# A change to a kernel

A Trainium2 kernel in raw Bass. Each change is traced through the code before it is run; then its result is given, and at the end why.

## The inputs

From the reference program:

~~~python
kernel_name = 'mk_adaln_ffn_d2_seqx_r8_21e392'
~~~

The reference program's inputs, by name, type and shape:

~~~text
x: float32 [128, 32, 512]
cond_128: float32 [128, 128]
fside_S_0: float32 [32]
L0_cond_weight: float32 [32, 8, 9]
L0_cond_c_weight: float32 [32, 128]
L0_ffn_W_base: float32 [512, 512]
L0_ffn_b_base: float32 [512]
L0_ffn_W_router: float32 [8, 512]
L0_ffn_A: float32 [8, 16, 512]
L0_ffn_B: float32 [8, 512, 16]
L1_cond_W0: float32 [128, 128]
L1_cond_b0: float32 [128]
L1_cond_W1: float32 [128, 128]
L1_cond_b1: float32 [128]
L1_cond_W2: float32 [128, 8]
L1_cond_b2: float32 [8]
L1_cond_weight: float32 [8, 32, 32, 1]
L1_cond_bias_k: float32 [8, 32]
L1_ffn_W_base: float32 [512, 512]
L1_ffn_b_base: float32 [512]
L1_ffn_W_router: float32 [8, 512]
L1_ffn_A: float32 [8, 16, 512]
L1_ffn_B: float32 [8, 512, 16]
~~~

## The kernel

This version passes the check below.

~~~python
import numpy as np
import concourse.bass as bass
from concourse import mybir
from contextlib import ExitStack
F32 = mybir.dt.float32
F32R = mybir.dt.float32r
U32 = mybir.dt.uint32
ALU = mybir.AluOpType
ACT = mybir.ActivationFunctionType
AX = mybir.AxisListType
P = 128
N, C, D = 128, 32, 512
SPT = P // C
TILES = N // SPT
TAPS, GROUPS = 9, 4
PH = 16
NB = D // PH
CG = C // GROUPS
REACH = PH // 2
WINDOWS = PH // REACH
XWIN = GROUPS * WINDOWS
QUART = 4
KT = D // P
assert NB * SPT == P and CG * PH == P and PH == QUART * KT
E, R = 8, 16
ER = E * R
AR = ER + E
SCALING = 2.0
LORA = SCALING / 2
ATT = 2 * N + 2 * E
FIRST_KS, LAST_KS = slice(0, 2), slice(2, 4)
HI, LO = 0, 1
DH = D // 2
OUT = slice(AR, AR + DH)
SPLITS = [(HI, HI), (HI, LO), (LO, HI)]
LAST = TILES - 1
LOOP_FROM = 3
UNROLL = 3
ROUNDS = (TILES - 2 - LOOP_FROM) // UNROLL - 1
assert LOOP_FROM + (ROUNDS + 1) * UNROLL == TILES - 2 and LOOP_FROM % UNROLL == 0
LINKS = [4, 5]
IOTA = slice(AR + DH, AR + DH + 2 * E)
EQUAL = slice(IOTA.stop, IOTA.stop + 2 * E)
WEIGHED = slice(EQUAL.stop, EQUAL.stop + 2 * E)
PACK = {"condT": N, "cw": C, "side": GROUPS, "W0": P, "W1": P, "W2": E, "b0": 1, "b1": 1,
        "b2": E, "ident": P, "iota": E, "own": SPT * E}
FIRST_PACK = N + C + GROUPS
def build(nc, d):
    ctx = ExitStack()
    with ctx:
        def sb(name, shape, dt=F32):
            return ctx.enter_context(nc.sbuf_tensor(name, shape, dt))
        def bank(name):
            return ctx.enter_context(nc.psum_tensor(name, [P, 512], F32))
        def sem(name):
            return ctx.enter_context(nc.semaphore(name))
        conv_w = sb("conv_w", [P, GROUPS, P // 2])
        wa_raw = [sb(f"wa_raw{y}", [P, KT, AR + DH]) for y in range(2)]
        wb_raw = [sb(f"wb_raw{y}", [P, KT, DH]) for y in range(2)]
        lb_raw = [sb(f"lb_raw{y}", [P, D]) for y in range(2)]
        wa = [sb(f"wa{y}", [P, 2, KT, AR + DH], F32R) for y in range(2)]
        wb = [sb(f"wb{y}", [P, 2, KT, DH], F32R) for y in range(2)]
        lb_w = [sb(f"lb_w{y}", [P, 2, D], F32R) for y in range(2)]
        bias = [sb(f"bias{y}", [P, D]) for y in range(2)]
        pack = sb("pack", [P, sum(PACK.values())])
        at = dict(zip(PACK, np.cumsum([0, *PACK.values()])))
        condT, cw_sb, side_sb, w0_sb, w1_sb, w2_sb, b0_sb, b1_sb, b2_sb, ident, iota, own = (
            pack[:, int(at[k]):int(at[k]) + n] for k, n in PACK.items())
        cw_wide = sb("cw_wide", [P, GROUPS * P])
        conv_bias = sb("conv_bias", [P, TILES, SPT * GROUPS])
        hid = sb("hid", [P, 2, N])
        att_m = sb("att_m", [P, SPT, E])
        att_mT = sb("att_mT", [SPT * E, N])
        kern_sb = sb("kern_sb", [SPT * E, C * C])
        bk_sb = sb("bk_sb", [SPT * E, P])
        mix_nat = sb("mix_nat", [P, C * C])
        mix = sb("mix", [P, N, C])
        mix_bias = sb("mix_bias", [P, TILES])
        ones = sb("ones", [P, P])
        k_sums = sb("k_sums", [P, 2, AR + D])
        k_sum = sb("k_sum", [P, AR + D])
        column_sums = sb("column_sums", [P, AR + D])
        x_win = [sb(f"x_win{n}", [P, XWIN, P]) for n in range(UNROLL)]
        x_tok = sb("x_tok", [P, D])
        xb = sb("xb", [P, D])
        y0 = sb("y0", [P, D])
        y_raw = [sb(f"y_raw{n}", [P, KT, P]) for n in range(UNROLL)]
        x1 = sb("x1", [P, D])
        passed = sb("passed", [P, D])
        base_bias = sb("base_bias", [P, D])
        x1b = sb("x1b", [P, D])
        x1b_last = sb("x1b_last", [P, D])
        zeros = sb("zeros", [P, D], F32R)
        yT = [[sb(f"yT{y}_{p}", [P, KT, P], F32R) for p in range(2)] for y in range(2)]
        res = sb("res", [P, D])
        res_last = sb("res_last", [P, D])
        top = [sb(f"top{y}", [P, 8]) for y in range(2)]
        top_i = [sb(f"top_i{y}", [P, 8], U32) for y in range(2)]
        half_top = [sb(f"half_top{y}", [P, 2]) for y in range(2)]
        wts = [sb(f"wts{y}", [P, 2]) for y in range(2)]
        gates = [sb(f"gates{y}", [P, E]) for y in range(2)]
        mark = sb("mark", [P, 1])
        hw = [sb(f"hw{y}", [P, ER]) for y in range(2)]
        hwT = [[sb(f"hwT{y}_{p}", [P, P], F32R) for p in range(2)] for y in range(2)]
        ps_conv = [bank(f"ps_conv{n}") for n in range(UNROLL)]
        ps_t0, ps_opening, ps_mix = ps_conv[1], ps_conv[2], bank("ps_mix")
        ps_out = [ctx.enter_context(nc.psum_tensor(f"ps_out{y}", [P, 2, 512], F32)) for y in range(2)]
        att = ps_opening[:, ATT:ATT + 4 * E].rearrange("p (a e) -> p a e", e=E)
        att_s = ps_opening[:, ATT + 4 * E:ATT + 4 * E + 4]
        ps_hwT = [ps_out[0][:, 1, 0:P], ps_out[1][:, 1, 0:P], ps_t0[:, 0:P]]
        l_wa, l_wb, l_lb, l_bias = ([sem(f"l_{n}{y}") for y in range(2)] for n in ("wa", "wb", "lb", "bias"))
        l_conv, l_pack, l_cond, l_kern = sem("l_conv"), sem("l_pack"), sem("l_cond"), sem("l_kern")
        x_opening = [sem(f"x_opening{t}") for t in range(LOOP_FROM + 2)]
        x_loaded, tok_loaded, stored = sem("x_loaded"), sem("tok_loaded"), sem("stored")
        wa_hi, wa_lo, wb_hi, wb_lo, lb_hi, lb_lo = (
            [sem(f"{n}{y}") for y in range(2)] for n in ("wa_hi", "wa_lo", "wb_hi", "wb_lo", "lb_hi", "lb_lo"))
        zeros_ready, ones_ready = sem("zeros_ready"), sem("ones_ready")
        cw_ready, cb_mm, cb_ready = sem("cw_ready"), sem("cb_mm"), sem("cb_ready")
        mlp_mm, mlp_act, mlp_dve = sem("mlp_mm"), sem("mlp_act"), sem("mlp_dve")
        mixk_mm, mixb_ready, mix_zero = sem("mixk_mm"), sem("mixb_ready"), sem("mix_zero")
        k_summed, sums_mm, sums_ready = sem("k_summed"), sem("sums_mm"), sem("sums_ready")
        mix_nat_ready, mix_stored, mix_loaded = sem("mix_nat_ready"), sem("mix_stored"), sem("mix_loaded")
        mix_first = sem("mix_first")
        names = ["xb", "conv", "y0", "yt", "x1", "x1b", "mix", "passed", "bb", "out"]
        s = {n: sem("s_" + n) for n in names}
        iota_ready = [sem("iota_ready0"), sem("iota_ready1")]
        for n in ["ar", "top", "half", "wts", "hw", "hwt", "hwh", "hwl", "yh", "yl", "base", "b", "route"]:
            s[n] = [sem(f"s_{n}{y}") for y in range(2)]
        last_half, bias_added = sem("last_half"), sem("bias_added")
        def need(eng, semaphore, value):
            if isinstance(value, int) and value <= 0:
                return
            eng.wait_ge(semaphore, value)
        def stages(eng, step):
            def at(t):
                step(t, t % UNROLL, lambda k: 0 <= t + k < TILES)
            for t in range(2, LOOP_FROM):
                at(t)
            with eng.Fori(0, ROUNDS) as i:
                t = i * UNROLL + LOOP_FROM
                for slot in range(UNROLL):
                    step(t + slot, slot, lambda k: True)
            for t in range(LOOP_FROM + ROUNDS * UNROLL, LAST):
                at(t)
        def turned(y, t):
            return ps_hwT[2] if isinstance(t, int) and t in (0, LAST) else ps_hwT[y]
        def out_banks(y, t):
            return ps_out[0] if isinstance(t, int) and t == LAST else ps_out[y]
        def features(y, t, part):
            return yT[0][part] if isinstance(t, int) and t == LAST else yT[y][part]
        def mixed():
            return ps_mix[:, :].rearrange("p (k t) -> p k t", t=P)
        def mixing(t):
            return mix[:, bass.ds(t * SPT, SPT), :].rearrange("p a b -> p (a b)")
        def mixing_half(q):
            return mix_nat[:, q * 512:(q + 1) * 512], (ps_mix[:, :], ps_out[1][:, 1, :])[q]
        block = ctx.enter_context(nc.Block())
        @block.sync
        def _(sp):
            def load_x(t, slot):
                need(sp, s["conv"], 2 * (t - UNROLL + 1))
                sp.dma_start(x_win[slot][:, :, :], d["x_win"][t]).then_inc(x_loaded, 16)
            def load_x_opening(t):
                need(sp, s["conv"], 2 * (t - UNROLL + 1))
                sp.dma_start(x_win[t % UNROLL][:, :, :], d["x_win"][t]).then_inc(x_opening[t], 16)
            def load_weights(y):
                sp.dma_start(wa_raw[y][:, :, :], d[f"wa{y}"]).then_inc(l_wa[y], 16)
                sp.dma_start(wb_raw[y][:, :, :], d[f"wb{y}"]).then_inc(l_wb[y], 16)
            def load_tok(t):
                need(sp, s["xb"], t)
                sp.dma_start(x_tok[:, :], d["x_tok"][t]).then_inc(tok_loaded, 16)
            sp.dma_start(pack[:, 0:FIRST_PACK], d["pack"][:, 0:FIRST_PACK]).then_inc(l_cond, 16)
            sp.dma_start(conv_w[:, :, :], d["conv_w"]).then_inc(l_conv, 16)
            load_x_opening(0)
            sp.dma_start(pack[:, FIRST_PACK:], d["pack"][:, FIRST_PACK:]).then_inc(l_pack, 16)
            sp.dma_start(wa_raw[0][:, :, :], d["wa0"]).then_inc(l_wa[0], 16)
            load_x_opening(1)
            sp.dma_start(kern_sb[:, :], d["kern"]).then_inc(l_kern, 16)
            sp.dma_start(bk_sb[:, :], d["bk"]).then_inc(l_kern, 16)
            sp.dma_start(lb_raw[0][:, :], d["lb0"]).then_inc(l_lb[0], 16)
            sp.dma_start(wb_raw[0][:, :, :], d["wb0"]).then_inc(l_wb[0], 16)
            load_tok(0)
            sp.dma_start(bias[0][:, :], d["bias0"]).then_inc(l_bias[0], 16)
            load_x_opening(2)
            sp.dma_start(wa_raw[1][:, :, :], d["wa1"]).then_inc(l_wa[1], 16)
            sp.dma_start(wb_raw[1][:, :, :], d["wb1"]).then_inc(l_wb[1], 16)
            load_x_opening(3)
            sp.wait_ge(mix_zero, 1)
            sp.wait_ge(mix_nat_ready, 2)
            for n in range(SPT):
                sp.dma_start(mix[n * C:(n + 1) * C, n, :],
                             mix_nat[n:n + 1, :].rearrange("p (i o) -> p i o", o=C)).then_inc(mix_first, 16)
            sp.dma_start(d["scratch"], mix_nat[:, :]).then_inc(mix_stored, 16)
            sp.dma_start(bias[1][:, :], d["bias1"]).then_inc(l_bias[1], 16)
            load_tok(1)
            sp.dma_start(lb_raw[1][:, :], d["lb1"]).then_inc(l_lb[1], 16)
            load_x_opening(4)
            sp.wait_ge(mix_stored, 16)
            for j in range(SPT):
                sp.dma_start(mix[j * C:(j + 1) * C, SPT + j::SPT, :],
                             d["scratch"][SPT + j::SPT, :].rearrange("t (i o) -> i t o", o=C)).then_inc(mix_loaded, 16)
            def store(t, result=res):
                sp.wait_ge(s["out"], t + 1)
                sp.dma_start(d["out"][t], result[:, :]).then_inc(stored, 16)
            def step(t, slot, has):
                load_tok(t + 1)
                if has(-2):
                    store(t - 2)
                if has(5):
                    load_x(t + 5, (slot + 5) % UNROLL)
            load_tok(2)
            for t in range(LOOP_FROM + 2, LOOP_FROM + 4):
                load_x(t, t % UNROLL)
            stages(sp, step)
            store(LAST - 2)
            store(LAST - 1)
            for half in range(2):
                sp.wait_ge(s["out"], LAST + 1 + half)
                sp.dma_start(d["out"][LAST][:, half * DH:(half + 1) * DH],
                             res_last[:, half * DH:(half + 1) * DH]).then_inc(stored, 16)
            sp.wait_ge(stored, 16 * (TILES + 1))
        @block.tensor
        def _(pe):
            mm = nc.tensor.matmul
            def convolve(slot, out):
                for g in range(GROUPS):
                    for window in range(WINDOWS):
                        rows = slice(window * REACH * CG, (window + 1) * REACH * CG)
                        last = mm(out[rows, :].rearrange("p (n g b) -> p n g b", g=GROUPS, b=NB)[:, :, g, :], conv_w[:, g, :],
                                  x_win[slot][:, g * WINDOWS + window, :].rearrange("p (n b) -> p n b", b=NB),
                                  start=True, stop=True, skip_group_check=True)
                        if g == GROUPS - 1:
                            last.then_inc(s["conv"], 1)
            def conv(t, of=0):
                if t == 0:
                    pe.wait_ge(l_conv, 16)
                if of == 0:
                    need(pe, s["y0"], t)
                else:
                    pe.wait_ge(sums_ready, 2)
                pe.wait_ge(x_opening[t], 16)
                convolve(t % UNROLL, ps_conv[of])
            def conv_three(t):
                pe.wait_ge(s["y0"], t)
                if isinstance(t, int) and t == LOOP_FROM + 2:
                    pe.wait_ge(sums_ready, 2)
                pe.wait_ge(x_loaded, 16 * (t - LOOP_FROM + 1))
                for n in range(UNROLL):
                    convolve((LOOP_FROM + 2 + n) % UNROLL, ps_conv[n])
            def first_product_0(ks):
                pe.wait_ge(l_wa[0], 16)
                pe.wait_ge(s["yt"], 1)
                for k in ks:
                    last = mm(ps_out[0][:, 0, 0:AR + DH], y_raw[0][:, k, :], wa_raw[0][:, k, :],
                              start=(k == 0), stop=(k == KT - 1), skip_group_check=True)
                if k == KT - 1:
                    last.then_inc(s["ar"][0], 1)
            def second_product_0(ks):
                pe.wait_ge(l_wb[0], 16)
                for k in ks:
                    last = mm(ps_out[0][:, 1, OUT], y_raw[0][:, k, :], wb_raw[0][:, k, :],
                              start=(k == 0), stop=False, skip_group_check=True)
                if k == KT - 1:
                    last.then_inc(s["base"][0], 1)
            def first_product(y, t, before_low=None):
                opens = isinstance(t, int) and t == 1 - y
                if opens:
                    pe.wait_ge(wa_hi[y], 2)
                    if y == 1:
                        pe.wait_ge(mix_nat_ready, 2)
                if not (y == 1 and isinstance(t, int) and t == LAST):
                    need(pe, s["x1"] if y == 0 else s["out"], t)
                pe.wait_ge(s["yh"][y], t + y)
                for n, (dp, wp) in enumerate(SPLITS):
                    if wp == LO and opens:
                        pe.wait_ge(wa_lo[y], 2)
                    if dp == LO:
                        if before_low:
                            before_low()
                        pe.wait_ge(s["yl"][y], t + y)
                    for k in range(KT):
                        last = mm(out_banks(y, t)[:, 0, 0:AR + DH], features(y, t, dp)[:, k, :], wa[y][:, wp, k, :],
                                  start=(n == 0 and k == 0), stop=(n == len(SPLITS) - 1 and k == KT - 1),
                                  skip_group_check=True)
                last.then_inc(s["ar"][y], 1)
            def second_product(y, t, before_low=None):
                if isinstance(t, int) and t == 1 - y:
                    pe.wait_ge(wb_hi[y], 1)
                    pe.wait_ge(wb_lo[y], 1)
                for n, (dp, wp) in enumerate(SPLITS):
                    if dp == LO and before_low:
                        before_low()
                    for k in range(KT):
                        last = mm(out_banks(y, t)[:, 1, OUT], features(y, t, dp)[:, k, :], wb[y][:, wp, k, :],
                                  start=(n == 0 and k == 0), stop=False, skip_group_check=True)
                last.then_inc(s["base"][y], 1)
            def turn_hw(y, t):
                pe.wait_ge(s["hw"][y], t + 1)
                if y == 1 and isinstance(t, int) and t == 0:
                    pe.wait_ge(sums_ready, 2)
                mm(turned(y, t), hw[y][:, :], ident, is_transpose=True,
                   start=isinstance(t, int) and t in (0, LAST), stop=True,
                   skip_group_check=True).then_inc(s["hwt"][y], 1)
            def b_product(y, t):
                if isinstance(t, int) and t == 0:
                    pe.wait_ge(lb_hi[y], 1)
                    pe.wait_ge(lb_lo[y], 1)
                pe.wait_ge(s["hwh"][y], t + 1)
                for half in range(2):
                    for n, (dp, wp) in enumerate(SPLITS):
                        if half == 0 and dp == LO:
                            pe.wait_ge(s["hwl"][y], t + 1)
                        last = mm(out_banks(y, t)[:, half, OUT], hwT[y][dp][:, :],
                                  lb_w[y][:, wp, half * DH:(half + 1) * DH],
                                  start=False, stop=(n == len(SPLITS) - 1), skip_group_check=True)
                    if half == 0 and y == 1 and isinstance(t, int) and t == LAST:
                        last.then_inc(last_half, 1)
                last.then_inc(s["b"][y], 1)
            def mix_product(t):
                need(pe, s["yl"][1], t)
                pe.wait_ge(s["x1"], t + 1)
                if isinstance(t, int) and t < 2:
                    pe.wait_ge(mix_first if t == 0 else mix_loaded, 16 * SPT)
                for k in range(KT):
                    last = mm(ps_mix[:, k * P:(k + 1) * P], x1[:, k * P:(k + 1) * P], mixing(t), start=True, stop=True)
                last.then_inc(s["mix"], 1)
            def keep_busy(count):
                pe.wait_ge(zeros_ready, 1)
                for _ in range(count):
                    mm(ps_out[0][:, 0, :], zeros[:, 0:P], zeros[:, :], start=True, stop=True)
            def biases_product(g):
                return mm(ps_t0[:, g * N:(g + 1) * N], cw_wide[:, g * P:(g + 1) * P], condT, start=True, stop=True)
            keep_busy(4)
            pe.wait_ge(l_cond, 16)
            pe.wait_ge(cw_ready, 1)
            for g in range(GROUPS):
                last = biases_product(g)
            last.then_inc(cb_mm, 1)
            def kernel_scores():
                pe.wait_ge(mlp_act, 2)
                mm(ps_opening[:, 2 * N:2 * N + E], hid[:, 1, :], w2_sb, start=True, stop=True).then_inc(mlp_mm, 1)
            def turn_probabilities():
                pe.wait_ge(mlp_dve, 9)
                nc.tensor.transpose(ps_opening[0:SPT * E, 0:N], att_m[:, :, :].rearrange("p a b -> p (a b)"),
                                    ident).then_inc(mlp_mm, 1)
            def mixing_biases():
                pe.wait_ge(mlp_dve, 10)
                pe.wait_ge(l_kern, 32)
                mm(ps_opening[:, N:2 * N], bk_sb[:, :], att_mT[:, :], start=True, stop=True).then_inc(mlp_mm, 1)
            def mixing_matrices(q):
                mm(mixing_half(q)[1], att_mT[:, :], kern_sb[:, q * 512:(q + 1) * 512],
                   start=True, stop=True).then_inc(mixk_mm, 1)
            def column_sums_product():
                pe.wait_ge(ones_ready, 1)
                pe.wait_ge(k_summed, 3)
                pe.wait_ge(mixb_ready, 1)
                mm(ps_t0[:, 0:AR + DH], ones[:, :], k_sum[:, 0:AR + DH], start=True, stop=True)
                mm(ps_opening[:, 0:DH], ones[:, :], k_sum[:, AR + DH:AR + D], start=True, stop=True).then_inc(sums_mm, 1)
            def step(t, slot, has):
                first_product(0, t)
                if has(-2):
                    turn_hw(1, t - 2)
                mix_product(t - 1)
                if has(-2):
                    b_product(1, t - 2)
                second_product(0, t)
                if isinstance(t, int) and t == 2:
                    conv(4, of=1)
                elif has(2) and slot == 0:
                    conv_three(t + 2)
                first_product(1, t - 1, before_low=lambda: turn_hw(0, t))
                b_product(0, t)
                second_product(1, t - 1)
            conv(0)
            pe.wait_ge(l_pack, 16)
            mm(ps_opening[:, 0:N], w0_sb, condT, start=True, stop=True).then_inc(mlp_mm, 1)
            keep_busy(2)
            pe.wait_ge(mlp_act, 1)
            mm(ps_opening[:, N:2 * N], w1_sb, hid[:, 0, :], start=True, stop=True).then_inc(mlp_mm, 1)
            keep_busy(1)
            first_product_0(range(0, 1))
            kernel_scores()
            first_product_0(range(1, KT))
            turn_probabilities()
            conv(1)
            mixing_biases()
            mixing_matrices(0)
            mixing_matrices(1)
            second_product_0(range(0, 2))
            pe.wait_ge(cb_ready, 1)
            turn_hw(0, 0)
            second_product_0(range(2, KT))
            b_product(0, 0)
            conv(2)
            first_product(0, 1)
            second_product(0, 1)
            mix_product(0)
            turn_hw(0, 1)
            conv(3)
            first_product(1, 0, before_low=column_sums_product)
            b_product(0, 1)
            second_product(1, 0)
            stages(pe, step)
            first_product(0, LAST)
            turn_hw(1, LAST - 2)
            mix_product(LAST - 1)
            b_product(1, LAST - 2)
            second_product(0, LAST, before_low=lambda: turn_hw(0, LAST))
            b_product(0, LAST)
            first_product(1, LAST - 1)
            mix_product(LAST)
            second_product(1, LAST - 1)
            first_product(1, LAST, before_low=lambda: turn_hw(1, LAST - 1))
            b_product(1, LAST - 1)
            second_product(1, LAST)
            turn_hw(1, LAST)
            b_product(1, LAST)
        @block.scalar
        def _(act):
            def copy(dst, src):
                return nc.scalar.activation(dst, src, ACT.Copy)
            def high_wa_part(y, ks):
                act.wait_ge(l_wa[y], 16)
                copy(wa[y][:, HI, ks, :], wa_raw[y][:, ks, :]).then_inc(wa_hi[y], 1)
            def high_wb(y):
                act.wait_ge(l_wb[y], 16)
                copy(wb[y][:, HI, :, :], wb_raw[y][:, :, :]).then_inc(wb_hi[y], 1)
            def high_lb(y):
                act.wait_ge(l_lb[y], 16)
                nc.scalar.activation(lb_w[y][:, HI, :], lb_raw[y][:, :], ACT.Copy, scale=LORA).then_inc(lb_hi[y], 1)
            def probabilities():
                act.wait_ge(mlp_dve, 3)
                nc.scalar.activation(att[:, 2, :], att[:, 1, :], ACT.Tanh).then_inc(mlp_act, 1)
            def weigh(y, t):
                act.wait_ge(s["top"][y], t + 1)
                nc.scalar.activation(half_top[y][:, :], top[y][:, 0:2], ACT.Copy, scale=0.5).then_inc(s["half"][y], 1)
                act.wait_ge(s["half"][y], t + 1)
                for k in range(2):
                    nc.scalar.activation(wts[y][:, k:k + 1], top[y][:, 1 - k:2 - k], ACT.Tanh, scale=-0.5,
                                         bias=half_top[y][:, k:k + 1]).then_inc(s["wts"][y], 1)
            def high_y(t, slot):
                act.wait_ge(s["yt"], t + 1)
                if not (isinstance(t, int) and t == 1):
                    act.wait_ge(s["base"][0], t)
                copy(yT[0][HI][:, :, :], y_raw[slot][:, :, :]).then_inc(s["yh"][0], 1)
            def save_sums():
                act.wait_ge(sums_mm, 1)
                copy(column_sums[:, 0:AR + DH], ps_t0[:, 0:AR + DH]).then_inc(sums_ready, 1)
                copy(column_sums[:, AR + DH:AR + D], ps_opening[:, 0:DH]).then_inc(sums_ready, 1)
            def pass_bias(t):
                if isinstance(t, int) and t == 0:
                    act.wait_ge(sums_ready, 2)
                    act.wait_ge(mixb_ready, 1)
                if isinstance(t, int) and t == 1:
                    act.wait_ge(s["x1b"], 1)
                else:
                    need(act, s["bb"], t)
                nc.scalar.activation(passed[:, :], column_sums[:, AR:AR + D], ACT.Copy,
                                     scale=mix_bias[:, bass.ds(t, 1)]).then_inc(s["passed"], 1)
            def turned_hw(y, t):
                act.wait_ge(s["hwt"][y], t + 1)
                need(act, s["b"][y], t)
                copy(hwT[y][HI][:, :], turned(y, t)).then_inc(s["hwh"][y], 1)
            def turned1(t):
                act.wait_ge(s["mix"], t + 1)
                if isinstance(t, int) and t == LAST:
                    act.wait_ge(s["base"][0], LAST + 1)
                else:
                    need(act, s["base"][1], t)
                copy(features(1, t, HI)[:, :, :], mixed()).then_inc(s["yh"][1], 1)
            def step(t, slot, has):
                if has(-2):
                    turned_hw(1, t - 2)
                weigh(0, t)
                turned1(t - 1)
                high_y(t + 1, (slot + 1) % UNROLL)
                turned_hw(0, t)
                weigh(1, t - 1)
                pass_bias(t)
            nc.scalar.preload_act_table(ACT.Gelu)
            act.wait_ge(l_cond, 16)
            copy(cw_wide[:, :].rearrange("p (g o c) -> p g o c", o=PH, c=CG),
                 cw_sb.rearrange("p (g c) -> p g c", c=CG).unsqueeze(2).to_broadcast([P, GROUPS, PH, CG])
                 ).then_inc(cw_ready, 1)
            act.wait_ge(l_pack, 16)
            act.wait_ge(mlp_mm, 1)
            nc.scalar.activation(hid[:, 0, :], ps_opening[:, 0:N], ACT.Gelu, bias=b0_sb).then_inc(mlp_act, 1)
            act.wait_ge(mlp_mm, 2)
            nc.scalar.activation(hid[:, 1, :], ps_opening[:, N:2 * N], ACT.Gelu, bias=b1_sb).then_inc(mlp_act, 1)
            probabilities()
            high_wa_part(0, FIRST_KS)
            high_wa_part(0, LAST_KS)
            weigh(0, 0)
            high_lb(0)
            high_wb(0)
            def mixing_copy(q):
                act.wait_ge(mixk_mm, q + 1)
                copy(*mixing_half(q)).then_inc(mix_nat_ready, 1)
            mixing_copy(0)
            mixing_copy(1)
            turned_hw(0, 0)
            high_y(1, 1)
            high_wa_part(1, FIRST_KS)
            high_wa_part(1, LAST_KS)
            high_wb(1)
            weigh(0, 1)
            turned1(0)
            turned_hw(0, 1)
            high_y(2, 2)
            save_sums()
            weigh(1, 0)
            pass_bias(0)
            high_lb(1)
            pass_bias(1)
            stages(act, step)
            turned_hw(1, LAST - 2)
            weigh(0, LAST)
            turned1(LAST - 1)
            turned_hw(0, LAST)
            pass_bias(LAST)
            weigh(1, LAST - 1)
            turned1(LAST)
            turned_hw(1, LAST - 1)
            weigh(1, LAST)
            turned_hw(1, LAST)
        @block.vector
        def _(dve):
            v = nc.vector
            def low(dst, src, hi):
                return v.tensor_tensor(dst, src, hi, ALU.subtract)
            def low_wa_part(y, ks, n):
                dve.wait_ge(wa_hi[y], n)
                low(wa[y][:, LO, ks, :], wa_raw[y][:, ks, :], wa[y][:, HI, ks, :].bitcast(F32)).then_inc(wa_lo[y], 1)
            def low_wb(y):
                dve.wait_ge(wb_hi[y], 1)
                low(wb[y][:, LO, :, :], wb_raw[y][:, :, :], wb[y][:, HI, :, :].bitcast(F32)).then_inc(wb_lo[y], 1)
            def low_lb(y):
                dve.wait_ge(lb_hi[y], 1)
                v.scalar_tensor_tensor(out=lb_w[y][:, LO, :], in0=lb_raw[y][:, :], scalar=LORA,
                                       in1=lb_w[y][:, HI, :].bitcast(F32), op0=ALU.mult,
                                       op1=ALU.subtract).then_inc(lb_lo[y], 1)
            v.memset(zeros[:, :].bitcast(F32), 0.0).then_inc(zeros_ready, 1)
            def biases():
                dve.wait_ge(l_cond, 16)
                dve.wait_ge(cb_mm, 1)
                v.tensor_tensor(conv_bias[:, :, :].rearrange("p t (n g) -> p g (t n)", g=GROUPS),
                                ps_t0[:, :].rearrange("p (g x) -> p g x", g=GROUPS),
                                side_sb.unsqueeze(2).to_broadcast([P, GROUPS, N]), ALU.add).then_inc(cb_ready, 1)
            def scores():
                dve.wait_ge(mlp_mm, 3)
                v.tensor_tensor(att[:, 0, :], ps_opening[:, 2 * N:2 * N + E], b2_sb, ALU.add).then_inc(mlp_dve, 1)
                dve.wait_ge(mlp_dve, 1)
                v.tensor_reduce(att_s[:, 0:1], att[:, 0, :], AX.X, ALU.max).then_inc(mlp_dve, 1)
                dve.wait_ge(mlp_dve, 2)
                v.tensor_scalar(att[:, 1, :], att[:, 0, :], att_s[:, 0:1], 0.5, ALU.subtract,
                                ALU.mult).then_inc(mlp_dve, 1)
            def probabilities():
                dve.wait_ge(mlp_act, 3)
                v.tensor_scalar(att[:, 1, :], att[:, 2, :], -1.0, 1.0, ALU.mult, ALU.add).then_inc(mlp_dve, 1)
                dve.wait_ge(mlp_dve, 4)
                v.reciprocal(att[:, 3, :], att[:, 1, :]).then_inc(mlp_dve, 1)
                dve.wait_ge(mlp_dve, 5)
                v.tensor_scalar(att[:, 0, :], att[:, 3, :], 2.0, -1.0, ALU.mult, ALU.add).then_inc(mlp_dve, 1)
                dve.wait_ge(mlp_dve, 6)
                v.tensor_reduce(att_s[:, 1:2], att[:, 0, :], AX.X, ALU.add).then_inc(mlp_dve, 1)
                dve.wait_ge(mlp_dve, 7)
                v.reciprocal(att_s[:, 2:3], att_s[:, 1:2]).then_inc(mlp_dve, 1)
                dve.wait_ge(mlp_dve, 8)
                v.scalar_tensor_tensor(out=att_m[:, :, :], in0=att[:, 0:1, :].to_broadcast([P, SPT, E]),
                                       scalar=att_s[:, 2:3], in1=own.rearrange("p (j e) -> p j e", e=E), op0=ALU.mult,
                                       op1=ALU.mult).then_inc(mlp_dve, 1)
            def turned_probabilities():
                dve.wait_ge(mlp_mm, 4)
                v.tensor_copy(att_mT[:, :], ps_opening[0:SPT * E, 0:N]).then_inc(mlp_dve, 1)
            def mixing_biases():
                dve.wait_ge(mlp_mm, 5)
                v.tensor_reduce(mix_bias[:, :], ps_opening[:, N:2 * N].rearrange("p (t j) -> p t j", j=SPT),
                                AX.X, ALU.add).then_inc(mixb_ready, 1)
            def pairs(y, t, columns):
                return out_banks(y, t)[:, 0, columns].rearrange("p (k e) -> p k e", e=E)
            def done(y, t, n):
                dve.wait_ge(s["route"][y], t * LINKS[y] + n)
            def held():
                v.memset(mark[:, :], 0.0)
            def add_mixing_bias(t, out, columns):
                return v.scalar_tensor_tensor(out=out[:, 0, columns], in0=column_sums[:, columns],
                                              scalar=mix_bias[:, bass.ds(t, 1)], in1=out[:, 0, columns],
                                              op0=ALU.mult, op1=ALU.add)
            def choose(y, t, between=None):
                def link(instruction):
                    instruction.then_inc(s["route"][y], 1)
                out = out_banks(y, t)
                logits = out[:, 0, ER:AR]
                if isinstance(t, int) and t == 0:
                    dve.wait_ge(s["ar"][y], 1)
                    if y == 1:
                        dve.wait_ge(sums_ready, 1)
                    v.tensor_copy(pairs(y, t, IOTA), iota.unsqueeze(1).to_broadcast([P, 2, E])).then_inc(iota_ready[y], 1)
                dve.wait_ge(s["ar"][y], t + 1)
                if y == 1:
                    columns = slice(ER, AR) if isinstance(t, int) and t == LAST else slice(0, AR)
                    link(add_mixing_bias(t, out, columns))
                    done(y, t, 1)
                held()
                v.max(top[y][:, :], logits).then_inc(s["top"][y], 1)
                if between:
                    between()
                dve.wait_ge(s["top"][y], t + 1)
                held()
                link(v.max_index(top_i[y][:, :], top[y][:, :], logits))
                done(y, t, y + 1)
                link(v.tensor_tensor(pairs(y, t, EQUAL), pairs(y, t, IOTA),
                                     top_i[y][:, 0:2].unsqueeze(2).to_broadcast([P, 2, E]), ALU.is_equal))
            def gate(y, t):
                def link(instruction):
                    instruction.then_inc(s["route"][y], 1)
                done(y, t, y + 2)
                dve.wait_ge(s["wts"][y], (t + 1) * 2)
                link(v.scalar_tensor_tensor(out=pairs(y, t, WEIGHED), in0=wts[y][:, :].unsqueeze(2).to_broadcast([P, 2, E]),
                                            scalar=1.0, in1=pairs(y, t, EQUAL), op0=ALU.add, op1=ALU.mult))
                done(y, t, y + 3)
                link(v.tensor_reduce(gates[y][:, :], pairs(y, t, WEIGHED).rearrange("p k e -> p e k"), AX.X, ALU.add))
                done(y, t, y + 4)
                v.tensor_tensor(hw[y][:, :].rearrange("p (e r) -> p e r", e=E),
                                out_banks(y, t)[:, 0, 0:ER].rearrange("p (e r) -> p e r", e=E),
                                gates[y][:, :].unsqueeze(2).to_broadcast([P, E, R]),
                                ALU.mult).then_inc(s["hw"][y], 1)
            def turned_hw(y, t):
                dve.wait_ge(s["hwh"][y], t + 1)
                low(hwT[y][LO][:, :], turned(y, t), hwT[y][HI][:, :].bitcast(F32)).then_inc(s["hwl"][y], 1)
            def halves(features):
                return features[:, :].rearrange("p (h d) -> p h d", h=2)
            def result(t, residual=x1b):
                dve.wait_ge(s["b"][1], t + 1)
                dve.wait_ge(s["x1b"], t + 1)
                need(dve, stored, t * 16)
                v.tensor_tensor(halves(res), ps_out[1][:, :, OUT], halves(residual), ALU.add).then_inc(s["out"], 1)
            def last_result():
                dve.wait_ge(s["x1b"], LAST + 1)
                for half in range(2):
                    if half == 0:
                        dve.wait_ge(last_half, 1)
                    else:
                        dve.wait_ge(s["b"][1], LAST + 1)
                    v.tensor_tensor(halves(res_last)[:, half, :], out_banks(1, LAST)[:, half, OUT],
                                    halves(base_bias)[:, half, :], ALU.add).then_inc(s["out"], 1)
            def middle(t):
                dve.wait_ge(s["b"][0], t + 1)
                dve.wait_ge(s["xb"], t + 1)
                need(dve, s["mix"], t)
                if isinstance(t, int) and t == 1:
                    dve.wait_ge(s["bb"], 1)
                else:
                    need(dve, s["x1b"], t)
                v.tensor_tensor(halves(x1), ps_out[0][:, :, OUT], halves(xb), ALU.add).then_inc(s["x1"], 1)
            def conv_out(t, slot, out=ps_conv[0]):
                dve.wait_ge(s["conv"], 2 * (t + 1))
                if isinstance(t, int) and t == 0:
                    dve.wait_ge(cb_ready, 1)
                need(dve, s["yt"], t)
                the_bias = conv_bias[:, bass.ds(t, 1), :].rearrange("p a c -> p (a c)")
                v.tensor_tensor(y0[:, :].rearrange("p (c b) -> p c b", b=NB), out[:, :].rearrange("p (c b) -> p c b", b=NB),
                                the_bias.unsqueeze(2).to_broadcast([P, SPT * GROUPS, NB]), ALU.add).then_inc(s["y0"], 1)
                dve.wait_ge(s["y0"], t + 1)
                need(dve, s["yl"][0], t - UNROLL)
                v.transpose(y_raw[slot][:, :, :].rearrange("p k (c o) -> p c k o", o=CG),
                            y0[:, :].rearrange("p (c b) -> p c b", b=NB)).then_inc(s["yt"], 1)
            def turned1(t):
                dve.wait_ge(s["yh"][1], t + 1)
                low(features(1, t, LO)[:, :, :], mixed(), features(1, t, HI)[:, :, :].bitcast(F32)).then_inc(s["yl"][1], 1)
            def step(t, slot, has):
                choose(0, t)
                if has(-2):
                    turned_hw(1, t - 2)
                gate(0, t)
                if has(-2):
                    result(t - 2)
                turned1(t - 1)
                if isinstance(t, int) and t == 2:
                    conv_out(3, 0)
                elif has(2):
                    conv_out(t + 2, (slot + 2) % UNROLL, ps_conv[slot])
                turned_hw(0, t)
                choose(1, t - 1, between=lambda: middle(t))
                gate(1, t - 1)
                if isinstance(t, int) and t == 2:
                    conv_out(4, 1, ps_conv[1])
            biases()
            conv_out(0, 0)
            dve.wait_ge(l_pack, 16)
            scores()
            probabilities()
            turned_probabilities()
            choose(0, 0)
            gate(0, 0)
            conv_out(1, 1)
            low_lb(0)
            turned_hw(0, 0)
            mixing_biases()
            low_wb(0)
            middle(0)
            conv_out(2, 2)
            low_wa_part(1, FIRST_KS, 1)
            choose(0, 1)
            gate(0, 1)
            low_wa_part(1, LAST_KS, 2)
            turned1(0)
            turned_hw(0, 1)
            low_wb(1)
            choose(1, 0)
            middle(1)
            gate(1, 0)
            low_lb(1)
            stages(dve, step)
            choose(0, LAST)
            turned_hw(1, LAST - 2)
            gate(0, LAST)
            turned1(LAST - 1)
            turned_hw(0, LAST)
            result(LAST - 2)
            middle(LAST)
            choose(1, LAST - 1)
            turned1(LAST)
            gate(1, LAST - 1)
            turned_hw(1, LAST - 1)
            choose(1, LAST)
            add_mixing_bias(LAST, out_banks(1, LAST), slice(0, ER)).then_inc(bias_added, 1)
            dve.wait_ge(bias_added, 1)
            gate(1, LAST)
            result(LAST - 1, x1b_last)
            turned_hw(1, LAST)
            last_result()
        @block.gpsimd
        def _(pool):
            g = nc.gpsimd
            def low_y(t, slot):
                pool.wait_ge(s["yh"][0], t)
                g.tensor_tensor(yT[0][LO][:, :, :], y_raw[slot][:, :, :], yT[0][HI][:, :, :].bitcast(F32),
                                ALU.subtract).then_inc(s["yl"][0], 1)
            def form_xb(t):
                pool.wait_ge(tok_loaded, 16 * (t + 1))
                need(pool, s["x1"], t)
                g.tensor_tensor(xb[:, :], x_tok[:, :], bias[0][:, :], ALU.add).then_inc(s["xb"], 1)
            def form_base_bias(t):
                pool.wait_ge(s["passed"], t + 1)
                need(pool, s["x1b"], t)
                g.tensor_tensor(base_bias[:, :], passed[:, :], bias[1][:, :], ALU.add).then_inc(s["bb"], 1)
            def form_x1b(t, dst=x1b):
                if dst is x1b:
                    need(pool, s["out"], t)
                pool.wait_ge(s["x1"], t + 1)
                pool.wait_ge(s["bb"], t + 1)
                g.tensor_tensor(dst[:, :], x1[:, :], base_bias[:, :], ALU.add).then_inc(s["x1b"], 1)
            def step(t, slot, has):
                form_base_bias(t - 1)
                form_xb(t)
                if isinstance(t, int) and t == 2:
                    form_x1b(t - 1)
                    low_y(t + 1, (slot + 1) % UNROLL)
                else:
                    low_y(t + 1, (slot + 1) % UNROLL)
                    form_x1b(t - 1)
            g.memset(mix[:, :, :], 0.0).then_inc(mix_zero, 1)
            g.memset(ones[:, :], 1.0).then_inc(ones_ready, 1)
            for n, ks in enumerate((FIRST_KS, LAST_KS)):
                pool.wait_ge(wa_hi[0], n + 1)
                g.tensor_tensor(wa[0][:, LO, ks, :], wa_raw[0][:, ks, :], wa[0][:, HI, ks, :].bitcast(F32),
                                ALU.subtract).then_inc(wa_lo[0], 1)
            pool.wait_ge(l_bias[0], 16)
            form_xb(0)
            low_y(1, 1)
            pool.wait_ge(l_wa[1], 16)
            g.tensor_tensor(k_sums[:, :, 0:AR + DH], wa_raw[1][:, 0:2, :], wa_raw[1][:, 2:4, :],
                            ALU.add).then_inc(k_summed, 1)
            pool.wait_ge(l_wb[1], 16)
            g.tensor_tensor(k_sums[:, :, AR + DH:AR + D], wb_raw[1][:, 0:2, :], wb_raw[1][:, 2:4, :],
                            ALU.add).then_inc(k_summed, 1)
            pool.wait_ge(k_summed, 2)
            g.tensor_tensor(k_sum[:, :], k_sums[:, 0, :], k_sums[:, 1, :], ALU.add).then_inc(k_summed, 1)
            form_xb(1)
            pool.wait_ge(l_bias[1], 16)
            pool.wait_ge(s["x1"], 1)
            g.tensor_tensor(base_bias[:, :], x1[:, :], bias[1][:, :], ALU.add).then_inc(s["bb"], 1)
            low_y(2, 2)
            pool.wait_ge(s["passed"], 1)
            pool.wait_ge(s["bb"], 1)
            g.tensor_tensor(x1b[:, :], base_bias[:, :], passed[:, :], ALU.add).then_inc(s["x1b"], 1)
            stages(pool, step)
            form_base_bias(LAST - 1)
            form_xb(LAST)
            form_x1b(LAST - 1, dst=x1b_last)
            form_base_bias(LAST)
            form_x1b(LAST, dst=base_bias)
def kernel(**inputs):
    import numpy as np
    import concourse.bacc as bacc
    from concourse.bass_utils import run_bass_kernel_spmd as run
    i = {k: np.asarray(v) for k, v in inputs.items()}
    x = i["x"]
    lead = TAPS // 2
    xp = np.zeros((TILES, SPT, GROUPS, CG, NB + 1, PH), x.dtype)
    xp.reshape(TILES, SPT, GROUPS, CG, (NB + 1) * PH)[..., lead:lead + D] = x.reshape(TILES, SPT, GROUPS, CG, D)
    windows = np.stack([xp.reshape(TILES, SPT, GROUPS, CG, -1)[..., n * REACH:n * REACH + D].reshape(
        TILES, SPT, GROUPS, CG, NB, PH) for n in range(WINDOWS)])
    x_win = windows.transpose(1, 6, 4, 3, 0, 2, 5).reshape(TILES, P, XWIN, P)
    w = i["L0_cond_weight"]
    conv_w = np.zeros((GROUPS, PH, CG, REACH, CG), w.dtype)
    for g in range(GROUPS):
        for k in range(TAPS):
            for po in range(REACH):
                conv_w[g, po + k, :, po, :] = w[g * CG:(g + 1) * CG, :, k].T
    wk = i["L1_cond_weight"][..., 0]
    kern = np.tile(wk.transpose(0, 2, 1).reshape(E, C * C), (SPT, 1))
    bk = np.zeros((SPT, E, SPT, C), wk.dtype)
    for j in range(SPT):
        bk[j, :, j, :] = i["L1_cond_bias_k"]
    def weights(layer, order):
        wb, a, r, b = (i[f"L{layer}_ffn_{n}"] for n in ("W_base", "A", "W_router", "B"))
        return {
            f"wa{layer}": order(np.concatenate([a.reshape(ER, D).T, r.T, wb.T[:, :DH]], axis=1)),
            f"wb{layer}": order(wb.T[:, DH:]),
            f"lb{layer}": b.transpose(0, 2, 1).reshape(ER, D),
            f"bias{layer}": np.tile(i[f"L{layer}_ffn_b_base"], (P, 1)),
        }
    f = np.float32
    pack = {
        "condT": i["cond_128"].T,
        "cw": i["L0_cond_c_weight"].T,
        "side": np.tile(i["fside_S_0"].reshape(GROUPS, CG).T, (PH, 1)),
        "W0": i["L1_cond_W0"], "W1": i["L1_cond_W1"], "W2": i["L1_cond_W2"],
        "b0": i["L1_cond_b0"][:, None], "b1": i["L1_cond_b1"][:, None],
        "b2": np.tile(i["L1_cond_b2"], (P, 1)),
        "ident": np.eye(P, dtype=f),
        "iota": np.tile(np.arange(E, dtype=f), (P, 1)),
        "own": np.repeat(np.tile(np.eye(SPT, dtype=f), (P // SPT, 1)), E, axis=1),
    }
    assert {k: a.shape[1] for k, a in pack.items()} == PACK
    arrays = {
        "x_win": x_win,
        "x_tok": x.reshape(TILES, P, D),
        "conv_w": conv_w.reshape(GROUPS, P, P // 2).transpose(1, 0, 2),
        **weights(0, lambda a: a.reshape(NB, QUART, KT, -1).transpose(1, 0, 2, 3).reshape(P, KT, -1)),
        **weights(1, lambda a: a.reshape(KT, P, -1).transpose(1, 0, 2)),
        "pack": np.concatenate(list(pack.values()), axis=1),
        "kern": kern, "bk": bk.reshape(SPT * E, P),
    }
    arrays = {k: np.ascontiguousarray(a) for k, a in arrays.items()}
    nc = bacc.Bacc("TRN2", target_bir_lowering=False, num_devices=1)
    d = {k: nc.dram_tensor(f"in_{k}", a.shape, F32, kind="ExternalInput").ap() for k, a in arrays.items()}
    d["out"] = nc.dram_tensor("out", (TILES, P, D), F32, kind="ExternalOutput").ap()
    d["scratch"] = nc.dram_tensor("scratch", (N, C * C), F32, kind="Internal").ap()
    build(nc, d)
    r = run(nc, [{f"in_{k}": a for k, a in arrays.items()}], core_ids=[0])
    return r.results[0]["out"].reshape(N, C, D)
~~~

## The check

Each version is built for the chip and then run in the instruction-level simulator with its race detector on. The run must end, and the outputs must be finite and agree with the reference within bounds. A version can fail by a data race, a semaphore race, a deadlock, NaN or inf, wrong values, a read of memory that it has not written, or a refusal by the build. The simulator fills memory that was never written with NaN and refuses most reads of bytes that still belong to an earlier tile.

## Change 1, to the kernel above

~~~diff
--- before.py
+++ after.py
@@ -120,7 +120,7 @@
         mixk_mm, mixb_ready, mix_zero = sem("mixk_mm"), sem("mixb_ready"), sem("mix_zero")
         k_summed, sums_mm, sums_ready = sem("k_summed"), sem("sums_mm"), sem("sums_ready")
         mix_nat_ready, mix_stored, mix_loaded = sem("mix_nat_ready"), sem("mix_stored"), sem("mix_loaded")
-        mix_first = sem("mix_first")
+        mix_first = [sem("mix_first0"), sem("mix_first1")]
         names = ["xb", "conv", "y0", "yt", "x1", "x1b", "mix", "passed", "bb", "out"]
         s = {n: sem("s_" + n) for n in names}
         iota_ready = [sem("iota_ready0"), sem("iota_ready1")]
@@ -187,18 +187,22 @@
             load_x_opening(3)
             sp.wait_ge(mix_zero, 1)
             sp.wait_ge(mix_nat_ready, 2)
-            for n in range(SPT):
-                sp.dma_start(mix[n * C:(n + 1) * C, n, :],
-                             mix_nat[n:n + 1, :].rearrange("p (i o) -> p i o", o=C)).then_inc(mix_first, 16)
+            def mix_rows(t):
+                for j in range(SPT):
+                    n = t * SPT + j
+                    sp.dma_start(mix[j * C:(j + 1) * C, n, :],
+                                 mix_nat[n:n + 1, :].rearrange("p (i o) -> p i o", o=C)).then_inc(mix_first[t], 16)
+            mix_rows(0)
             sp.dma_start(d["scratch"], mix_nat[:, :]).then_inc(mix_stored, 16)
             sp.dma_start(bias[1][:, :], d["bias1"]).then_inc(l_bias[1], 16)
             load_tok(1)
+            mix_rows(1)
             sp.dma_start(lb_raw[1][:, :], d["lb1"]).then_inc(l_lb[1], 16)
             load_x_opening(4)
             sp.wait_ge(mix_stored, 16)
             for j in range(SPT):
-                sp.dma_start(mix[j * C:(j + 1) * C, SPT + j::SPT, :],
-                             d["scratch"][SPT + j::SPT, :].rearrange("t (i o) -> i t o", o=C)).then_inc(mix_loaded, 16)
+                sp.dma_start(mix[j * C:(j + 1) * C, 2 * SPT + j::SPT, :],
+                             d["scratch"][2 * SPT + j::SPT, :].rearrange("t (i o) -> i t o", o=C)).then_inc(mix_loaded, 16)
             def store(t, result=res):
                 sp.wait_ge(s["out"], t + 1)
                 sp.dma_start(d["out"][t], result[:, :]).then_inc(stored, 16)
@@ -320,7 +324,7 @@
                 need(pe, s["yl"][1], t)
                 pe.wait_ge(s["x1"], t + 1)
                 if isinstance(t, int) and t < 2:
-                    pe.wait_ge(mix_first if t == 0 else mix_loaded, 16 * SPT)
+                    pe.wait_ge(mix_first[t], 16 * SPT)
                 for k in range(KT):
                     last = mm(ps_mix[:, k * P:(k + 1) * P], x1[:, k * P:(k + 1) * P], mixing(t), start=True, stop=True)
                 last.then_inc(s["mix"], 1)
@@ -370,6 +374,8 @@
                     conv_three(t + 2)
                 first_product(1, t - 1, before_low=lambda: turn_hw(0, t))
                 b_product(0, t)
+                if isinstance(t, int) and t == 2:
+                    pe.wait_ge(mix_loaded, 16 * SPT)
                 second_product(1, t - 1)
             conv(0)
             pe.wait_ge(l_pack, 16)
~~~

### Trace

1. The hunks in order.
 - Semaphores: `mix_first` becomes a list of two, `mix_first0` and `mix_first1`.
 - SP queue: `mix_rows(0)` replaces the old loop, and `mix_rows(1)` is new after `load_tok(1)`. The scratch reload starts at `2 * SPT + j` instead of `SPT + j`. Buffers: `mix`, `mix_nat`, `d["scratch"]`. Semaphores: `mix_first[0]`, `mix_first[1]`, `mix_loaded`.
 - PE `mix_product`: for t = 0 and 1 the wait becomes `mix_first[t]` at 64.
 - PE `step`: at t == 2 a wait on `mix_loaded` at 64 goes between `b_product(0, t)` and `second_product(1, t - 1)`.

2. Names and the semaphore budget. `mix_first` was used in the SP loop and in `mix_product`, and both now index it. The index is a plain int: `mix_rows(0)`, `mix_rows(1)`, and `isinstance(t, int) and t < 2` in PE. The other integer calls to `mix_product` are `mix_product(LAST-1)` = 30 and `mix_product(LAST)` = 31, which never index the list. Counting every `sem(` gives about 91 semaphores of the 256 on the core, of which some are reserved. This closes.

3. Indices of `mix_rows`. For t = 0: n = 0..3 and j = 0..3, so destination `mix[j*32:(j+1)*32, n, :]` matches the old loop exactly. For t = 1: n = 4..7, with destination partitions 0-31, 32-63, 64-95, 96-127 and second index 4, 5, 6, 7. The old strided load `mix[j*C:(j+1)*C, SPT + j::SPT, :]` started at 4 + j on partitions 32j, so its first column is the same place. The source `mix_nat[n:n+1, :]` has 1024 elements seen as [1, 32, 32]. The scratch form read row n as `(i o)` with i going to partitions, and the direct DMA reads the same order. Token n stands on partition n of `mix_nat`, since `att_mT` has N columns as the stationary operand. The values agree.

4. Legality of the new DMA. The source names one partition in dim 0 and then only steps along that row, with elements 0..1023. The destination takes its 32 partitions from dim 0 and 32 contiguous floats after. The Trainium skill's DMA page warns about SBUF patterns whose later dims step partitions, and neither side does that. The number of runs is 32, far from the 65,535 per engine limit. Closed.

5. Coverage after the reload moved. The new slice `2*SPT + j::SPT` for j = 0 gives 8, 12, ..., 124, which is 30 columns; for j = 3 it gives 11, ..., 127, also 30. Both source and destination have 30. Tiles 0 and 1 come from `mix_rows`, and tiles 2..31 from scratch. Is any block of a tile left at zero? Tile t needs token 4t + j on partitions 32j: tile 2 needs 8..11, the first reloaded columns, and tile 31 needs 124..127, the last. No gap and no overlap.

6. Do the new writes follow the memset and the copies? SP executes `sp.wait_ge(mix_zero, 1)` and `sp.wait_ge(mix_nat_ready, 2)` before either call. `mix_nat_ready` counts two ScalarE copies, one per half of `mix_nat`, so 2 means both. The memset increments `mix_zero` on completion. `mix_rows(1)` is later on the same sequencer, so it is issued after both waits. No later instruction writes `mix_nat`; the scratch store only reads it beside `mix_rows(1)`. Closed.

7. Semaphore counts. `mix_first[0]` receives 4 × 16 = 64 and is waited at 64 = `16 * SPT`. `mix_first[1]` likewise. The Trainium skill's DMA page says that two DMAs in flight on one semaphore can fill each other's count, and that an intermediate value does not tell which bytes have landed. Each wait here asks for the whole total of its semaphore, so no other increments can fill it. If both tiles shared one semaphore, a 64 could come from a mixture; the split into two prevents that. `mix_loaded` also totals 64 and is waited at 64. No race on a wait.

8. Who guards `mix_product(2)` now? PE order: `mix_product(0)` in the opening, then `stages` runs `step(2)` with integer t, as `range(2, LOOP_FROM)` = {2}. There `mix_product(1)` waits `mix_first[1]`. Later in the same step the guard `isinstance(t, int) and t == 2` holds, and PE waits `mix_loaded` ≥ 64. Then `Fori` begins with t = 3, whose `mix_product(t - 1)` is tile 2, reading columns 8..11. The wait comes before it on the same queue. A middle trip, t = 15, reads tile 14, loaded by the same four DMAs. The last, tile 31, is loaded too. The value never falls, so one wait suffices. Could the PE pull a weight load above the wait? The stationary operand is `x1`, not `mix`; `mix` is the moving operand of a matmul, and matmuls start in program order. Closed.

9. Accesses that now overlap in time. `mix_product(0)` reads columns 0..3 while `mix_rows(1)` may write columns 4..7: bytes 0..511 of a partition against 512..1023, disjoint. `mix_product(1)` reads 512..1023 while the reload may write from byte 1024 on, disjoint. The three DMA sets writing `mix` use columns 0..3, 4..7 and 8 up, with no common byte. The off-diagonal zeros that `mix_product(1)` reads were written by the Pool memset. The chain memset, `mix_zero`, SP wait, DMA issue, `mix_first[1]`, PE orders them. Closed.

10. Did anything rely on the old place of the `mix_loaded` wait? In the old `mix_product(1)` it implied that SP had passed `load_x_opening(4)` and that scratch was finished. `conv(4, of=1)` has its own `x_opening[4]` wait. `low_lb(1)` hangs on `lb_hi[1]`, which hangs on `l_lb[1]`. `base_bias` and `k_sums` wait on `l_bias[1]`, `l_wa[1]`, `l_wb[1]`. The scratch read waits `mix_stored` at 16, from one DMA. The `conv_three(5)` load waits on `x_loaded` at 48. No user is left bare.

11. Can the waits close a cycle? `mix_rows(1)` stands behind `load_tok(1)`, which needs `s["xb"]` ≥ 1. Pool's `form_xb(0)` needs `tok_loaded` and `l_bias[0]`, served by earlier SP loads, and `wa_hi[0]`, raised by ScalarE's copies, which stand behind `l_wa[0]` and the `mlp_mm` and `mlp_dve` waits; these need no later SP load. PE needs `mix_first[1]` only in `step(2)`. The reload stands behind `load_x_opening(4)`, which needs `s["conv"]` ≥ 4, reached by `conv(1)` in the opening, and behind `mix_stored`. Nothing SP waits for before the reload comes from PE's step 2 or later. The new PE wait therefore ends. `second_product(1, 1)` after it takes only its usual work; VectorE and ScalarE are delayed, not blocked.

12. Weighing. All index sets cover tiles 0 to 31 once, every count is a full total, and no SP wait depends on the delayed PE point. The riskiest access is the loop's `mix_product(2)` reading columns 8..11 with no `mix_loaded` wait inside `mix_product`. It is closed by `pe.wait_ge(mix_loaded, 16 * SPT)` at t == 2. The forecast is that the version passes.

Verdict before the run: it passes the check (chance of passing: 95 in 100).

### Result

The version passed the check.

## Why change 1 passed

A near version failed with a semaphore race:

~~~text
SemaphoreRace: PE (I-338) waits for semaphore $149 mix_first >= 64, which can be met by SP (I-71) (incremented it to 16), SP (I-72) (incremented it to 32), SP (I-73) (incremented it to 48), SP (I-74) (incremented it to 64) and also by SP (I-73) (incremented it to 48), SP (I-74) (incremented it to 64), SP (I-79) (incremented it to 80), SP (I-80) (incremented it to 96): on hardware the wait may pass after either.
~~~

From that version to this one:

~~~diff
--- before.py
+++ after.py
@@ -121,5 +121,5 @@
         k_summed, sums_mm, sums_ready = sem("k_summed"), sem("sums_mm"), sem("sums_ready")
         mix_nat_ready, mix_stored, mix_loaded = sem("mix_nat_ready"), sem("mix_stored"), sem("mix_loaded")
-        mix_first = sem("mix_first")
+        mix_first = [sem("mix_first0"), sem("mix_first1")]
         names = ["xb", "conv", "y0", "yt", "x1", "x1b", "mix", "passed", "bb", "out"]
         s = {n: sem("s_" + n) for n in names}
@@ -192,5 +192,5 @@
                     n = t * SPT + j
                     sp.dma_start(mix[j * C:(j + 1) * C, n, :],
-                                 mix_nat[n:n + 1, :].rearrange("p (i o) -> p i o", o=C)).then_inc(mix_first, 16)
+                                 mix_nat[n:n + 1, :].rearrange("p (i o) -> p i o", o=C)).then_inc(mix_first[t], 16)
             mix_rows(0)
             sp.dma_start(d["scratch"], mix_nat[:, :]).then_inc(mix_stored, 16)
@@ -325,5 +325,5 @@
                 pe.wait_ge(s["x1"], t + 1)
                 if isinstance(t, int) and t < 2:
-                    pe.wait_ge(mix_first, 16 * SPT * (t + 1))
+                    pe.wait_ge(mix_first[t], 16 * SPT)
                 for k in range(KT):
                     last = mm(ps_mix[:, k * P:(k + 1) * P], x1[:, k * P:(k + 1) * P], mixing(t), start=True, stop=True)
~~~

The change sends tiles 0 and 1 through two groups of four direct DMAs, `mix_rows(0)` and `mix_rows(1)`. The easiest place to break is PE's wait before `mix_product(0)`. SP never waits for the first group before it issues the second.

The near version put all eight increments on one `mix_first` and waited with `16 * SPT * (t + 1)`, which is 64 for tile 0. The message gives two ways to meet 64: I-71 to I-74, or I-73, I-74, I-79 and I-80. In the second way I-71 and I-72 may not have landed when PE reads tile 0.

Here `.then_inc(mix_first[t], 16)` and `pe.wait_ge(mix_first[t], 16 * SPT)` give each tile its own semaphore. Each total is 4 × 16 = 64, so all four DMAs must finish. The rule is in the message. The DMA page supports it: DMAs on one queue need not complete in issue order, and increments from different DMAs in flight on a shared semaphore can fill a count early. By that page the near version could also read stale blocks on a chip (not run).

Tiles 2 to 31 come from scratch. `pe.wait_ge(mix_loaded, 16 * SPT)` at `t == 2` precedes `mix_product(2)` on PE, and 64 is again the full total.

The trace in hindsight. The forecast was right. Step 7 decided it: each wait asks for the whole of its own semaphore, and a shared one could reach 64 by a mixture, which the near run shows. Steps 5 and 8 close the reload and tile 2.

Step 2 is false in one place: "The other integer calls to `mix_product` are `mix_product(LAST-1)` = 30 and `mix_product(LAST)` = 31". With `ROUNDS` = 8, `stages` also unrolls t = 27 to 30, giving integer calls for tiles 26 to 29, and `step(2)` gives tile 1. The guard `t < 2` keeps 26 to 29 from indexing, so the conclusion holds.

Step 12 is too broad in "no SP wait depends on the delayed PE point". SP's later waits do: `store(1)` waits for `s["out"]` at 2, which needs `b_product(1, 1)`, and PE issues that in step 3. What holds is step 11's narrower claim, that nothing SP waits for before the reload comes from PE's step 2 or later, and it is enough to rule out a cycle.

The recount gives 91 semaphores, 64 per DMA group and 30 reloaded columns for each j. No step rested on left-out lines.

To carry over. When a load is split into groups of DMAs that can be in flight together, check whether a wait for the first group's total can be met by increments of the second; if nothing waits for the first group before the second is issued, the first group's total on a shared semaphore does not identify which DMAs finished.
